# A change to a kernel

A Trainium2 kernel in Tile for eight cores. Each change is traced through the code before it is run; then its result is given, and at the end why.

## The inputs

From the reference program:

~~~python
kernel_name = 'mk_prb_d1_jaxref_r8_70d9e1'
~~~

The reference program's inputs, by name, type and shape, before any split over the cores:

~~~text
L0_attn_hidden_states: bfloat16 [1, 2048, 256]
L0_attn_Wq: bfloat16 [256, 256]
L0_attn_bq: bfloat16 [256]
L0_attn_Wk: bfloat16 [256, 256]
L0_attn_bk: bfloat16 [256]
L0_attn_Wv: bfloat16 [256, 256]
L0_attn_bv: bfloat16 [256]
L0_attn_Wo: bfloat16 [256, 256]
L0_attn_bo: bfloat16 [256]
L0_ffn_router_w: bfloat16 [8, 256]
L0_ffn_gate_w: bfloat16 [8, 176, 256]
L0_ffn_up_w: bfloat16 [8, 176, 256]
L0_ffn_down_w: bfloat16 [8, 256, 176]
~~~

## The kernel

This version passes the check below.

~~~python
import math
import numpy as np
import concourse.bass as bass
import concourse.tile as tile
from concourse import mybir
BF = mybir.dt.bfloat16
F32 = mybir.dt.float32
ACT = mybir.ActivationFunctionType
ALU = mybir.AluOpType
AX = mybir.AxisListType
N_CORES = 8
SEQ, HID, HEADS, HD = 2048, 256, 16, 16
E, I = 8, 176
IC = I // 2
START = math.ceil(0.1 * SEQ)
RECENT = math.ceil(0.25 * SEQ)
TOK = SEQ // N_CORES
SLOT0 = 2
SLOTS = [2, 3, 4, 5, 6, 7]
NKEY = {s: 128 for s in SLOTS}
NKEY[7] = START - 128
FRAC = 0.4375
SPAN = 304.0
GROUP = [list(range(N_CORES))]
EW = 2 * 2 * I + 2 * HID
CON = 128 + 128 + E + 2 + 4
def input_shard_spec():
    cores = ("core_a", "core_b", "hbm")
    return {
        "L0_ffn_gate_w": (cores, None, None),
        "L0_ffn_up_w": (cores, None, None),
        "L0_ffn_down_w": (cores, None, None),
    }
def _tables():
    import ml_dtypes
    theta = 1.0 / 10000.0 ** (np.arange(0, HD, 2, dtype=np.float32) / HD)
    d = np.arange(HD)
    sign = np.where(d % 2 == 0, 1.0, -1.0)
    tab = np.zeros((N_CORES, 128, 3, 2, HD), np.float32)
    p = np.arange(128)
    for r in range(N_CORES):
        for t, tok in enumerate((((r + 10) % 16) * 128 + p, r * TOK + 2 * p, r * TOK + 2 * p + 1)):
            ang = tok.astype(np.float32)[:, None] * theta[d // 2][None, :]
            tab[r, :, t, 0] = np.cos(ang)
            tab[r, :, t, 1] = np.sin(ang) * sign
    con = np.zeros((128, CON), np.float32)
    con[:, :128] = np.eye(128)
    for j in range(4):
        con[32 * j:32 * j + 16, 128 + 32 * j + 16] = -FRAC
        con[32 * j:32 * j + 16, 128 + 32 * j + 17] = -(1.0 - FRAC)
    con[:, 256:256 + E] = np.arange(E)
    row = np.arange(128) % 32
    con[:, 256 + E] = np.where(row == 17, SPAN, 0.0)
    con[:, 257 + E] = np.where(row == 17, 0.0, 3e38)
    return tab.astype(ml_dtypes.bfloat16), con.astype(ml_dtypes.bfloat16)
def kernel(tc: tile.TileContext, ins: dict, outs: list) -> None:
    nc = tc.nc
    x = ins["L0_attn_hidden_states"][0]
    out = outs[0][0]
    tab_np, con_np = _tables()
    tab_d = nc.inline_tensor(tab_np, name="rope")
    con_d = nc.inline_tensor(con_np, name="consts")
    def flat(ap):
        return ap.rearrange("p a b -> p (a b)")
    eng = mybir.EngineType
    with (
        tc.manual_schedule(engines={eng.PE, eng.Activation, eng.DVE, eng.Pool}),
        tc.sbuf_pool(name="big", bufs=1) as sb,
        tc.sbuf_pool(name="work", bufs=2) as wk,
        tc.sbuf_pool(name="pp", bufs=6) as pp,
        tc.psum_pool(name="ps", bufs=3) as ps,
        tc.psum_pool(name="po", bufs=1) as po,
        tc.psum_pool(name="pm", bufs=1) as pm,
    ):
        def spsum(shape, dt, nm):
            return ps.tile(shape, dt, tag="s", name=nm)
        def mpsum(shape, dt, nm):
            return pm.tile(shape, dt, tag="m", name=nm)
        nc.scalar.preload_act_table_set("natural_log_exp_and_others")
        con = sb.tile([128, CON], BF, name="con")
        xs = sb.tile([128, 3, HID], BF, name="xs")
        tab = sb.tile([128, 3, 2, HD], BF, name="tab")
        w_k = sb.tile([128, 2, HID], BF, name="w_k")
        w_q = sb.tile([128, 2, HID], BF, name="w_q")
        w_v = sb.tile([128, 2, HID], BF, name="w_v")
        w_o = sb.tile([128, 2, HID], BF, name="w_o")
        brow = sb.tile([1, 4, HID], BF, name="brow")
        rw = sb.tile([E, HID], BF, name="rw")
        wg = sb.tile([IC, 2, HID], BF, name="wg")
        wu = sb.tile([IC, 2, HID], BF, name="wu")
        wd = sb.tile([128, 2, I], BF, name="wd")
        def wload(eng, dst, nm):
            eng.dma_start(out=dst[:], in_=ins[nm][:, :].rearrange("(t p) d -> p t d", p=128))
        def bload(eng, i, nm):
            eng.dma_start(out=brow[:, i, :], in_=ins[nm][None, :])
        pid = nc.sync.partition_id()
        nc.scalar.dma_start(out=con[:], in_=con_d[:, :])
        wload(nc.scalar, w_k, "L0_attn_Wk")
        kblk = (pid + 10) & 15
        nc.sync.dma_start(out=xs[:, 0, :], in_=x[bass.ds(kblk * 128, 128), :])
        nc.sync.dma_start(out=xs[:, 1:3, :], in_=x[bass.ds(pid * TOK, TOK), :].rearrange("(p t) d -> p t d", t=2))
        nc.sync.dma_start(out=tab[:], in_=tab_d[bass.ds(pid, 1), :, :, :, :].rearrange("o p a b c -> (o p) a b c"))
        wload(nc.scalar, w_q, "L0_attn_Wq")
        wload(nc.scalar, w_v, "L0_attn_Wv")
        bload(nc.gpsimd, 0, "L0_attn_bk")
        bload(nc.gpsimd, 1, "L0_attn_bq")
        bload(nc.gpsimd, 2, "L0_attn_bv")
        nc.sync.dma_start(out=wg[:], in_=ins["L0_ffn_gate_w"][0].rearrange("(c p) d -> p c d", p=IC))
        nc.sync.dma_start(out=wu[:], in_=ins["L0_ffn_up_w"][0].rearrange("(c p) d -> p c d", p=IC))
        nc.sync.dma_start(out=wd[:], in_=ins["L0_ffn_down_w"][0].rearrange("(c p) i -> p c i", p=128))
        nc.gpsimd.dma_start(out=rw[:], in_=ins["L0_ffn_router_w"][:, :])
        bload(nc.gpsimd, 3, "L0_attn_bo")
        wload(nc.sync, w_o, "L0_attn_Wo")
        ident = con[:, 0:128]
        maskc = con[:, 128:256]
        eps = sb.tile([128, 1], F32, name="eps")
        nc.vector.memset(eps[:], 1e-5)
        ones = sb.tile([128, 128], BF, name="ones")
        nc.vector.memset(ones[:], 1.0)
        kpad = sb.tile([128, HEADS, 32], BF, name="kpad")
        nc.vector.memset(kpad[:], 0.0)
        nc.vector.memset(kpad[:, :, 16:18], 1.0)
        qpad = sb.tile([128, 2, HEADS, 32], BF, name="qpad")
        nc.vector.memset(qpad[:], 0.0)
        ew = sb.tile([128, EW], BF, name="ew")
        nc.vector.memset(ew[:, 4 * I:], 0.0)
        vx = sb.tile([128, HEADS, 32], BF, name="vx")
        nc.gpsimd.memset(vx[:], 1.0)
        wop = sb.tile([128, 2, HEADS, 32], BF, name="wop")
        scr = sb.tile([1, 8], BF, name="scr")
        st = sb.tile([128, 3, 6], F32, name="st")
        mv = sb.tile([128, 3, 2], F32, name="mv")
        lnv = sb.tile([128, 3], F32, name="lnv")
        rstd = sb.tile([128, 3], F32, name="rstd")
        xn = sb.tile([128, 3, HID], BF, name="xn")
        def stats(t):
            nc.vector.bn_stats(out=st[:, t, :], in_=xs[:, t, :])
        def aggr(t):
            nc.vector.bn_aggr(out=mv[:, t, :], in_=st[:, t, :])
        def rs(t0, t1):
            nc.scalar.activation(lnv[:, t0:t1], mv[:, t0:t1, 1], ACT.Ln, bias=eps[:])
            nc.scalar.activation(rstd[:, t0:t1], lnv[:, t0:t1], ACT.Exp, scale=-0.5)
        def norm(t):
            nc.vector.tensor_scalar(
                out=xn[:, t, :], in0=xs[:, t, :], scalar1=mv[:, t, 0:1], scalar2=rstd[:, t:t + 1],
                op0=ALU.subtract, op1=ALU.mult,
            )
        def wT(w, nm):
            p = spsum([128, 2, HID], BF, nm + "_ps")
            for hc in range(2):
                for et in range(2):
                    nc.tensor.transpose(p[:, hc, et * 128:(et + 1) * 128], w[:, et, hc * 128:(hc + 1) * 128], ident)
            t = sb.tile([128, 2, HID], BF, name=nm)
            nc.scalar.copy(t[:], p[:])
            return t
        def tok_T(srcs, nm):
            n = len(srcs)
            p = spsum([128, 2, n, 128], BF, nm + "_ps")
            for hc in range(2):
                for k, s in enumerate(srcs):
                    nc.tensor.transpose(p[:, hc, k, :], s[:, hc * 128:(hc + 1) * 128], ident)
            t = sb.tile([128, 2, n, 128], BF, name=nm)
            nc.scalar.copy(t[:], p[:])
            return t
        def project(dst, xt, t, w, b):
            nc.tensor.matmul(dst, lhsT=ones[0:1, :], rhs=brow[0:1, b, :], start=True, stop=False)
            for hc in range(2):
                nc.tensor.matmul(dst, lhsT=xt[:, hc, t, :], rhs=w[:, hc, :], start=False, stop=hc == 1)
        def rope_mul(src, n, t0, k):
            t = wk.tile([128, 2, HEADS, HD], BF, name=f"rope{k}")
            nc.vector.tensor_tensor(
                out=t[:, 0:n], in0=src.rearrange("p n (h d) -> p n h d", d=HD),
                in1=tab[:, t0:t0 + n, k, :][:, :, None, :].broadcast_to([128, n, HEADS, HD]), op=ALU.mult,
            )
            return t
        def rope_add(dst, tt, n):
            u, v, o = (z.rearrange("p n h (d two) -> p n h d two", two=2) for z in (tt[0][:, 0:n], tt[1][:, 0:n], dst))
            for b in range(2):
                nc.vector.tensor_add(o[:, :, :, :, b], u[:, :, :, :, b], v[:, :, :, :, 1 - b])
        wkT = wT(w_k, "wkT")
        stats(0)
        aggr(0)
        rs(0, 1)
        stats(1)
        stats(2)
        norm(0)
        xkT = tok_T([xn[:, 0, :]], "xkT")
        aggr(1)
        aggr(2)
        rs(1, 3)
        norm(1)
        norm(2)
        kps = spsum([128, 1, HID], F32, "kps")
        project(kps[:, 0, :], xkT, 0, wkT, 0)
        wqT = wT(w_q, "wqT")
        xqT = tok_T([xn[:, t, :] for t in (1, 2)], "xqT")
        rope_add(kpad[:, None, :, 0:HD], [rope_mul(kps[:], 1, 0, k) for k in range(2)], 1)
        ktp = spsum([128, 4, 128], BF, "ktp")
        for m in range(4):
            nc.tensor.transpose(ktp[:, m, :], kpad[:, 4 * m:4 * m + 4, :], ident)
        kown = sb.tile([128, 4, 128], BF, name="kown")
        nc.scalar.copy(kown[:, 0:2, :], ktp[:, 0:2, :])
        nc.scalar.copy(kown[:, 2:4, :], ktp[:, 2:4, :])
        qps = spsum([128, 2, HID], F32, "qps")
        for t in range(2):
            project(qps[:, t, :], xqT, t, wqT, 1)
        qr = [rope_mul(qps[:], 2, 1, 0)]
        sown = sb.tile([128, 8], BF, name="sown")
        nc.vector.tensor_reduce(out=sown[:, 0:4], in_=kown[:], axis=AX.X, op=ALU.max)
        nc.vector.tensor_reduce(out=sown[:, 4:8], in_=kown[:], axis=AX.X, op=ALU.min)
        wvT = wT(w_v, "wvT")
        vps = mpsum([128, 1, HID], F32, "vps")
        project(vps[:, 0, :], xkT, 0, wvT, 2)
        nc.scalar.copy(vx[:, :, 0:HD], vps[:, 0, :].rearrange("p (h d) -> p h d", d=HD))
        qr.append(rope_mul(qps[:], 2, 1, 1))
        rope_add(qpad[:, :, :, 0:HD], qr, 2)
        qT = spsum([128, 4, TOK], F32, "qT")
        for m in range(4):
            for t in range(2):
                nc.tensor.matmul(
                    qT[:, m, t * 128:(t + 1) * 128], lhsT=qpad[:, t, 4 * m:4 * m + 4, :], rhs=ident,
                    start=t == 0 and m % 2 == 0, stop=False, skip_group_check=True,
                )
        q0 = sb.tile([128, 4, TOK], BF, name="q0")
        qn = sb.tile([128, 4, TOK], BF, name="qn")
        for a, b in ((0, 2), (2, 0)):
            nc.vector.tensor_copy(q0[:, a:a + 2, :], qT[:, a:a + 2, :])
            nc.scalar.activation(qn[:, b:b + 2, :], qT[:, b:b + 2, :], ACT.Relu, scale=-1.0)
        gup = mpsum([128, 2, 2 * I], BF, "gup")
        for k, w in enumerate((wg, wu)):
            for ic in range(2):
                for hc in range(2):
                    nc.tensor.transpose(
                        gup[:, hc, k * I + ic * IC:k * I + (ic + 1) * IC],
                        w[:, ic, hc * 128:(hc + 1) * 128], con[0:IC, 0:IC],
                    )
        nc.scalar.copy(ew[:, 0:4 * I].rearrange("p (c f) -> p c f", c=2), gup[:])
        dnp = mpsum([IC, 2, HID], BF, "dnp")
        for hc in range(2):
            for ic in range(2):
                nc.tensor.transpose(dnp[:, ic, hc * 128:(hc + 1) * 128], wd[:, hc, ic * IC:(ic + 1) * IC], ident)
        nc.scalar.copy(ew[0:IC, 4 * I:EW].rearrange("p (c f) -> p c f", c=2), dnp[:])
        def gathered(shape, nm):
            return sb.tile([128, N_CORES] + shape, BF, name=nm)
        kall = [gathered([256], f"kall{i}") for i in range(2)]
        vall = [gathered([256], f"vall{i}") for i in range(2)]
        sall = gathered([8], "sall")
        ewa = gathered([4 * I], "ewa")
        ewd = gathered([2 * HID], "ewd")
        parts = [
            (kall[0], flat(kown[:, 0:2, :])), (sall, sown[:]), (vall[0], flat(vx[:, 0:8, :])),
            (kall[1], flat(kown[:, 2:4, :])), (vall[1], flat(vx[:, 8:16, :])),
            (ewa, ew[:, 0:4 * I]), (ewd, ew[:, 4 * I:]),
        ]
        with tc.collective(replica_groups=GROUP, shared_outs=[d[:] for d, _ in parts], sems=len(parts)) as cc:
            incs = [
                cc.remote_dma_broadcast_einops(dst[:], src, remote_sem=s, repeat="R p f -> S p R f")
                for (dst, src), s in zip(parts, cc.sems)
            ]
            for k, ((dst, _), s, inc) in enumerate(zip(parts, cc.sems, incs)):
                cc.wait_inc(s, inc, acquire=[dst[:]])
                nc.gpsimd.memset(scr[0:1, k:k + 1], 0.0)
                if k == 1:
                    nc.gpsimd.memset(wop[:], 0.0)
                    nc.gpsimd.tensor_copy(wop[:, :, :, 0:HD], w_o[:].rearrange("p c (h d) -> p c h d", d=HD))
        kst = sb.tile([128, 2, 4], F32, name="kst")
        nc.vector.tensor_reduce(
            out=kst[:, 0, :], in_=sall[:, SLOT0:, 0:4].rearrange("p r m -> p m r"), axis=AX.X, op=ALU.max)
        nc.vector.tensor_reduce(
            out=kst[:, 1, :], in_=sall[:, SLOT0:, 4:8].rearrange("p r m -> p m r"), axis=AX.X, op=ALU.min)
        nc.vector.tensor_sub(kst[:, 1, :], kst[:, 0, :], kst[:, 1, :])
        qa = [sb.tile([128, TOK], BF, name=f"qa{m}") for m in range(4)]
        def shift(m):
            kd = wk.tile([128, 2, 128], BF, name="kd")
            for k, src in enumerate((q0, qn)):
                nc.vector.tensor_scalar_mul(kd[:, k, :], maskc, kst[:, k, m:m + 1])
                nc.tensor.matmul(
                    qT[:, m, :], lhsT=kd[:, k, :], rhs=src[:, m, :], start=False, stop=k == 1, skip_group_check=True
                )
            nc.vector.tensor_scalar(
                out=qa[m][:], in0=qT[:, m, :], scalar1=con[:, 256 + E:257 + E], scalar2=con[:, 257 + E:258 + E],
                op0=ALU.add, op1=ALU.min,
            )
        otile = {}
        obuf = [sb.tile([128, TOK], BF, name=f"ob{m}") for m in range(4)]
        obT = [sb.tile([128, 8, 32], BF, name=f"obT{k}") for k in range(2)]
        for t in obT:
            nc.gpsimd.memset(t[:], 0.0)
        lmin = sb.tile([128, 4], F32, name="lmin")
        PAIRS = ((2, 3), (4, 5), (6, 7))
        def scores(m, pair):
            s = [spsum([128, 2, 2, TOK], F32, "sc") for _ in range(2)]
            for ci, c in enumerate(pair):
                for j in (2, 3, 0, 1):
                    nc.tensor.matmul(
                        s[j // 2][:, j % 2, ci, :],
                        lhsT=kall[m // 2][32 * j:32 * j + 32, c, (m % 2) * 128:(m % 2 + 1) * 128],
                        rhs=qa[m][32 * j:32 * j + 32, :], start=ci == 0, stop=ci == 1, tile_position=(32 * j, 0),
                        skip_group_check=True,
                    )
            return s
        def exps(s):
            p = []
            for k in range(2):
                t = pp.tile([128, 2, 2, TOK], BF, name="p")
                nc.scalar.activation(
                    t[:].rearrange("p a b c -> p (a b c)"), s[k][:].rearrange("p a b c -> p (a b c)"), ACT.Exp, scale=0.25
                )
                p.append(t)
            return p
        def pv(m, pair, p):
            if m not in otile:
                otile[m] = po.tile([128, TOK], F32, tag="o", name="o")
            o = otile[m]
            for ci, c in enumerate(pair):
                n = NKEY[c]
                for j in range(4):
                    h = 4 * (m % 2) + j
                    nc.tensor.matmul(
                        o[32 * j:32 * j + 32, :], lhsT=vall[m // 2][0:n, c, 32 * h:32 * h + 32],
                        rhs=p[j // 2][0:n, j % 2, ci, :],
                        start=c == SLOTS[0], stop=c == SLOTS[-1], tile_position=(0, 32 * j), skip_group_check=True,
                    )
        def finish_half(m):
            ot = wk.tile([128, 8, 32], F32, name="ot")
            nc.vector.transpose(ot[:].rearrange("p a b -> p (a b)"), otile[m][:])
            rl = wk.tile([128, 8], F32, name="rl")
            nc.vector.tensor_scalar_max(rl[:], ot[:, :, 16], 1e-35)
            nc.vector.tensor_reduce(out=lmin[:, m:m + 1], in_=rl[:], axis=AX.X, op=ALU.min)
            nc.vector.reciprocal(rl[:], rl[:])
            nc.vector.tensor_tensor(
                out=obT[m % 2][:, :, 0:HD], in0=ot[:, :, 0:HD], in1=rl[:, :, None].broadcast_to([128, 8, HD]), op=ALU.mult)
            nc.vector.transpose(obuf[m][:], flat(obT[m % 2][:]))
        fill = []
        def piece(cost):
            def add(fn):
                fill.append((cost, fn))
                return fn
            return add
        rT = sb.tile([128, 2, E], BF, name="rT")
        xrT = sb.tile([128, 2, 2, 128], BF, name="xrT")
        cs = sb.tile([128, E], F32, name="cs")
        lg = sb.tile([128, 2, E], F32, name="lg")
        top = sb.tile([128, 2, 8], F32, name="top")
        idx = sb.tile([128, 2, 8], mybir.dt.uint32, name="idx")
        idxf = sb.tile([128, 2], F32, name="idxf")
        oh = sb.tile([128, 2, E], BF, name="oh")
        dd = sb.tile([128, 2], F32, name="dd")
        wt = sb.tile([128, 2], F32, name="wt")
        ohT = sb.tile([8, 2, 128], BF, name="ohT")
        mask_d = nc.dram_tensor("mask_d", [E, TOK], BF)
        mk = sb.tile([128, E, TOK], BF, name="mk")
        woT = sb.tile([128, 4, HID], BF, name="woT")
        @piece(1)
        def _():
            rtp = mpsum([128, 2, E], BF, "rtp")
            for hc in range(2):
                nc.tensor.transpose(rtp[:, hc, :], rw[:, hc * 128:(hc + 1) * 128], con[0:E, 0:E])
            nc.vector.tensor_copy(rT[:], rtp[:])
        @piece(2)
        def _():
            xrp = mpsum([128, 2, 2, 128], BF, "xrp")
            for hc in range(2):
                for t in range(2):
                    nc.tensor.transpose(xrp[:, hc, t, :], xs[:, 1 + t, hc * 128:(hc + 1) * 128], ident)
            nc.vector.tensor_copy(xrT[:], xrp[:])
        @piece(2)
        def _():
            lgp = mpsum([128, 3, E], F32, "lgp")
            for t in range(2):
                for hc in range(2):
                    nc.tensor.matmul(lgp[:, t, :], lhsT=xrT[:, hc, t, :], rhs=rT[:, hc, :], start=hc == 0, stop=hc == 1)
            for hc in range(2):
                nc.tensor.matmul(lgp[:, 2, :], lhsT=ones[:], rhs=rT[:, hc, :], start=hc == 0, stop=hc == 1)
            nc.vector.tensor_scalar_mul(cs[:], lgp[:, 2, :], -1.0)
            for t in range(2):
                nc.vector.scalar_tensor_tensor(
                    out=lg[:, t, :], in0=cs[:], scalar=mv[:, 1 + t, 0:1], in1=lgp[:, t, :], op0=ALU.mult, op1=ALU.add
                )
            for t in range(2):
                nc.vector.max(out=top[:, t, :], in_=lg[:, t, :])
            for t in range(2):
                nc.vector.max_index(out=idx[:, t, :], in_max=top[:, t, :], in_values=lg[:, t, :])
            nc.vector.tensor_copy(idxf[:], idx[:, :, 0])
            for t in range(2):
                nc.vector.tensor_scalar(
                    out=oh[:, t, :], in0=con[:, 256:256 + E], scalar1=idxf[:, t:t + 1], scalar2=None, op0=ALU.is_equal
                )
            nc.vector.tensor_sub(dd[:], top[:, :, 1], top[:, :, 0])
            nc.vector.tensor_mul(dd[:], dd[:], rstd[:, 1:3])
        @piece(1)
        def _():
            ohp = mpsum([8, 2, 128], BF, "ohp")
            for t in range(2):
                nc.tensor.transpose(ohp[:, t, :], oh[:, t, :], ident)
            nc.vector.tensor_copy(ohT[:], ohp[:])
            nc.sync.dma_start(out=mask_d[:, :], in_=flat(ohT[:]))
            nc.sync.dma_start(out=mk[:], in_=mask_d[:, :][None, :, :].broadcast_to([128, E, TOK]))
        @piece(3)
        def _():
            wop_ps = mpsum([128, 4, HID], BF, "wop_ps")
            for m in range(4):
                for et in range(2):
                    nc.tensor.transpose(wop_ps[:, m, et * 128:(et + 1) * 128], wop[:, et, 4 * m:4 * m + 4, :], ident)
            nc.vector.tensor_copy(woT[:], wop_ps[:])
            nc.scalar.activation(wt[:], dd[:], ACT.Exp)
            nc.vector.tensor_scalar_add(wt[:], wt[:], 1.0)
            nc.vector.reciprocal(wt[:], wt[:])
        xm = [sb.tile([128, 2, TOK], BF, name=f"xm{e}") for e in range(E)]
        def mask_x(e):
            nc.vector.tensor_tensor(
                out=xm[e][:], in0=xqT[:].rearrange("p c t k -> p c (t k)"),
                in1=mk[:, e, :][:, None, :].broadcast_to([128, 2, TOK]), op=ALU.mult,
            )
        actT = sb.tile([128, 2, TOK], BF, name="actT")
        nc.gpsimd.memset(actT[:], 0.0)
        am = [sb.tile([128, 2, TOK], BF, name=f"am{e}") for e in range(E)]
        def mask_a(e):
            nc.vector.tensor_tensor(
                out=am[e][:], in0=actT[:], in1=mk[:, e, :][:, None, :].broadcast_to([128, 2, TOK]), op=ALU.mult)
        gu = {}
        gsb = [sb.tile([128, 2, I], F32, name=f"gsb{t}") for t in range(2)]
        sgs = [sb.tile([128, I], F32, name=f"sg{t}") for t in range(2)]
        def gate_up(t, e):
            if e == 0:
                gu[t] = mpsum([128, 2, I], F32, "gu")
            if t == 0:
                mask_x(e)
            for hc in range(2):
                nc.tensor.matmul(
                    flat(gu[t][:]), lhsT=xm[e][:, hc, t * 128:(t + 1) * 128],
                    rhs=ewa[:, e, hc * 2 * I:(hc + 1) * 2 * I],
                    start=e == 0 and hc == 0, stop=e == E - 1 and hc == 1,
                )
            if e == E - 1:
                nc.vector.tensor_copy(gsb[t][:], gu[t][:])
        def silu_exp(t):
            nc.scalar.activation(sgs[t][:], gsb[t][:, 0, :], ACT.Exp, scale=-1.0)
        def silu(t):
            sg = sgs[t]
            nc.vector.tensor_scalar_add(sg[:], sg[:], 1.0)
            nc.vector.reciprocal(sg[:], sg[:])
            nc.vector.scalar_tensor_tensor(
                out=gsb[t][:, 0, :], in0=gsb[t][:, 0, :], scalar=wt[:, t:t + 1], in1=sg[:], op0=ALU.mult, op1=ALU.mult)
            act = wk.tile([128, I], BF, name="act")
            nc.vector.tensor_mul(act[:], gsb[t][:, 1, :], gsb[t][:, 0, :])
            ap = mpsum([IC, 2, 128], BF, "actp")
            for ic in range(2):
                nc.tensor.transpose(ap[:, ic, :], act[:, ic * IC:(ic + 1) * IC], ident)
            nc.vector.tensor_copy(actT[0:IC, :, t * 128:(t + 1) * 128], ap[:])
        for t in range(2):
            for e in range(E):
                fill.append((2, lambda t=t, e=e: gate_up(t, e)))
        fill.append((0, None))
        fill.append((1, lambda: (silu_exp(0), silu_exp(1))))
        fill.append((0, None))
        fill.append((1, lambda: (silu(0), silu(1))))
        fill.append((0, None))
        ymoe = sb.tile([128, 2, HID], F32, name="ymoe")
        ytile = {}
        def down(e):
            if e == 0:
                ytile["y"] = mpsum([128, 2, HID], F32, "y")
            y = ytile["y"]
            mask_a(e)
            for t in range(2):
                for ic in range(2):
                    nc.tensor.matmul(
                        y[:, t, :], lhsT=am[e][:, ic, t * 128:(t + 1) * 128],
                        rhs=ewd[:, e, ic * HID:(ic + 1) * HID],
                        start=e == 0 and t == 0 and ic == 0, stop=False, skip_group_check=True,
                    )
            if e == E - 1:
                for t in range(2):
                    nc.tensor.matmul(
                        y[:, t, :], lhsT=ones[0:1, :], rhs=brow[0:1, 3, :], start=False, stop=True, skip_group_check=True)
                nc.vector.tensor_add(ymoe[:], y[:], xs[:, 1:3, :])
        for e in range(E):
            fill.append((4, lambda e=e: down(e)))
        def run_fill(budget):
            while fill and budget > 0:
                c, fn = fill.pop(0)
                if fn is None:
                    return
                fn()
                budget -= c
        units = [(m, pair) for m in range(4) for pair in PAIRS]
        shift(0)
        s = scores(*units[0])
        for m in range(1, 4):
            shift(m)
        for u, (m, pair) in enumerate(units):
            p = exps(s)
            run_fill(4 if u else 1)
            if u + 1 < len(units):
                s = scores(*units[u + 1])
            run_fill(3 if u else 0)
            pv(m, pair, p)
            if pair == PAIRS[-1]:
                finish_half(m)
        while fill:
            run_fill(100)
        z = mpsum([128, 2, HID], F32, "z")
        for m in range(4):
            for t in range(2):
                nc.tensor.matmul(
                    z[:, t, :], lhsT=obuf[m][:, t * 128:(t + 1) * 128], rhs=woT[:, m, :],
                    start=m == 0 and t == 0, stop=m == 3, skip_group_check=True,
                )
        res = sb.tile([128, 2, HID], BF, name="res")
        allr = [sb.tile([128, N_CORES, HID], BF, name=f"allr{t}") for t in range(2)]
        nc.vector.tensor_add(res[:, 0, :], z[:, 0, :], ymoe[:, 0, :])
        nc.vector.tensor_add(res[:, 1, :], z[:, 1, :], ymoe[:, 1, :])
        with tc.collective(replica_groups=GROUP, shared_outs=[a[:] for a in allr], sems=2) as cc:
            incs = [
                cc.remote_dma_broadcast_einops(allr[t][:], res[:, t, :], remote_sem=cc.sems[t], repeat="R p f -> S p R f")
                for t in range(2)
            ]
            for t in range(2):
                cc.wait_inc(cc.sems[t], incs[t], acquire=[allr[t][:]])
                nc.gpsimd.memset(scr[0:1, t:t + 1], 0.0)
        o4 = out.rearrange("(r p t) d -> p r t d", p=128, t=2)
        for t in range(2):
            nc.sync.dma_start(out=o4[:, :, t, :], in_=allr[t][:])
~~~

## The check

Each version is built for the chip and then run in the instruction-level simulator with its race detector on. The run must end, and the outputs must be finite and agree with the reference within bounds. A version can fail by a data race, a semaphore race, a deadlock, NaN or inf, wrong values, a read of memory that it has not written, or a refusal by the build. The simulator fills memory that was never written with NaN and refuses most reads of bytes that still belong to an earlier tile. Tile gives a tile its slot at its first write; tiles of one tag take their slots in the order in which the code first writes them, while other ready work may be reordered; a deadlock over slots is found when the kernel is built. The race detector takes semaphore waits and drains, with what follows from them, as order. Queue order serves between TensorE's matmuls and transposes, except in the row-tile case below; on another engine it does not order a compute instruction's write after an earlier compute instruction's read, whatever the distance. It also counts as data races, when nothing orders them, two engines on one PSUM bank and 32-partition quadrant, reads included; two matmuls from different row tiles of one tiling mode into one bank and quadrant; and two Pool instructions in which different Q7 cores both read or both write the same 16 partitions, the cores being counted from each operand's start partition. A wait on an engine's compute instruction covers its earlier compute instructions. Most reads of SBUF or PSUM bytes last written under another tensor's name are refused, padding included.

## Change 1, to the kernel above

~~~diff
--- before.py
+++ after.py
@@ -101,7 +101,7 @@
         nc.sync.dma_start(out=xs[:, 1:3, :], in_=x[bass.ds(pid * TOK, TOK), :].rearrange("(p t) d -> p t d", t=2))
         nc.sync.dma_start(out=tab[:], in_=tab_d[bass.ds(pid, 1), :, :, :, :].rearrange("o p a b c -> (o p) a b c"))
         wload(nc.scalar, w_q, "L0_attn_Wq")
-        wload(nc.scalar, w_v, "L0_attn_Wv")
+        wload(nc.gpsimd, w_v, "L0_attn_Wv")
         bload(nc.gpsimd, 0, "L0_attn_bk")
         bload(nc.gpsimd, 1, "L0_attn_bq")
         bload(nc.gpsimd, 2, "L0_attn_bv")
@@ -145,14 +145,12 @@
                 out=xn[:, t, :], in0=xs[:, t, :], scalar1=mv[:, t, 0:1], scalar2=rstd[:, t:t + 1],
                 op0=ALU.subtract, op1=ALU.mult,
             )
-        def wT(w, nm):
+        def wT_ps(w, nm):
             p = spsum([128, 2, HID], BF, nm + "_ps")
             for hc in range(2):
                 for et in range(2):
                     nc.tensor.transpose(p[:, hc, et * 128:(et + 1) * 128], w[:, et, hc * 128:(hc + 1) * 128], ident)
-            t = sb.tile([128, 2, HID], BF, name=nm)
-            nc.scalar.copy(t[:], p[:])
-            return t
+            return p
         def tok_T(srcs, nm):
             n = len(srcs)
             p = spsum([128, 2, n, 128], BF, nm + "_ps")
@@ -166,66 +164,38 @@
             nc.tensor.matmul(dst, lhsT=ones[0:1, :], rhs=brow[0:1, b, :], start=True, stop=False)
             for hc in range(2):
                 nc.tensor.matmul(dst, lhsT=xt[:, hc, t, :], rhs=w[:, hc, :], start=False, stop=hc == 1)
-        def rope_mul(src, n, t0, k):
-            t = wk.tile([128, 2, HEADS, HD], BF, name=f"rope{k}")
+        def rope_mul(src, t0, k, nm):
+            t = sb.tile([128, HEADS, HD], BF, name=nm)
             nc.vector.tensor_tensor(
-                out=t[:, 0:n], in0=src.rearrange("p n (h d) -> p n h d", d=HD),
-                in1=tab[:, t0:t0 + n, k, :][:, :, None, :].broadcast_to([128, n, HEADS, HD]), op=ALU.mult,
+                out=t[:], in0=src.rearrange("p (h d) -> p h d", d=HD),
+                in1=tab[:, t0, k, :][:, None, :].broadcast_to([128, HEADS, HD]), op=ALU.mult,
             )
             return t
-        def rope_add(dst, tt, n):
-            u, v, o = (z.rearrange("p n h (d two) -> p n h d two", two=2) for z in (tt[0][:, 0:n], tt[1][:, 0:n], dst))
+        def rope_add(dst, tt):
+            u, v, o = (z.rearrange("p h (d two) -> p h d two", two=2) for z in (tt[0][:], tt[1][:], dst))
             for b in range(2):
-                nc.vector.tensor_add(o[:, :, :, :, b], u[:, :, :, :, b], v[:, :, :, :, 1 - b])
-        wkT = wT(w_k, "wkT")
+                nc.vector.tensor_add(o[:, :, :, b], u[:, :, :, b], v[:, :, :, 1 - b])
+        wkT = sb.tile([128, 2, HID], BF, name="wkT")
+        wqT = sb.tile([128, 2, HID], BF, name="wqT")
+        wvT = sb.tile([128, 2, HID], BF, name="wvT")
+        rT = sb.tile([128, 2, E], BF, name="rT")
+        xrT = sb.tile([128, 2, 2, 128], BF, name="xrT")
+        wk_ps = wT_ps(w_k, "wk")
+        nc.scalar.copy(wkT[:], wk_ps[:])
+        wq_ps = wT_ps(w_q, "wq")
         stats(0)
         aggr(0)
         rs(0, 1)
         stats(1)
         stats(2)
-        norm(0)
-        xkT = tok_T([xn[:, 0, :]], "xkT")
         aggr(1)
         aggr(2)
         rs(1, 3)
+        norm(0)
+        nc.vector.tensor_copy(wqT[:], wq_ps[:])
         norm(1)
         norm(2)
-        kps = spsum([128, 1, HID], F32, "kps")
-        project(kps[:, 0, :], xkT, 0, wkT, 0)
-        wqT = wT(w_q, "wqT")
-        xqT = tok_T([xn[:, t, :] for t in (1, 2)], "xqT")
-        rope_add(kpad[:, None, :, 0:HD], [rope_mul(kps[:], 1, 0, k) for k in range(2)], 1)
-        ktp = spsum([128, 4, 128], BF, "ktp")
-        for m in range(4):
-            nc.tensor.transpose(ktp[:, m, :], kpad[:, 4 * m:4 * m + 4, :], ident)
-        kown = sb.tile([128, 4, 128], BF, name="kown")
-        nc.scalar.copy(kown[:, 0:2, :], ktp[:, 0:2, :])
-        nc.scalar.copy(kown[:, 2:4, :], ktp[:, 2:4, :])
-        qps = spsum([128, 2, HID], F32, "qps")
-        for t in range(2):
-            project(qps[:, t, :], xqT, t, wqT, 1)
-        qr = [rope_mul(qps[:], 2, 1, 0)]
-        sown = sb.tile([128, 8], BF, name="sown")
-        nc.vector.tensor_reduce(out=sown[:, 0:4], in_=kown[:], axis=AX.X, op=ALU.max)
-        nc.vector.tensor_reduce(out=sown[:, 4:8], in_=kown[:], axis=AX.X, op=ALU.min)
-        wvT = wT(w_v, "wvT")
-        vps = mpsum([128, 1, HID], F32, "vps")
-        project(vps[:, 0, :], xkT, 0, wvT, 2)
-        nc.scalar.copy(vx[:, :, 0:HD], vps[:, 0, :].rearrange("p (h d) -> p h d", d=HD))
-        qr.append(rope_mul(qps[:], 2, 1, 1))
-        rope_add(qpad[:, :, :, 0:HD], qr, 2)
-        qT = spsum([128, 4, TOK], F32, "qT")
-        for m in range(4):
-            for t in range(2):
-                nc.tensor.matmul(
-                    qT[:, m, t * 128:(t + 1) * 128], lhsT=qpad[:, t, 4 * m:4 * m + 4, :], rhs=ident,
-                    start=t == 0 and m % 2 == 0, stop=False, skip_group_check=True,
-                )
-        q0 = sb.tile([128, 4, TOK], BF, name="q0")
-        qn = sb.tile([128, 4, TOK], BF, name="qn")
-        for a, b in ((0, 2), (2, 0)):
-            nc.vector.tensor_copy(q0[:, a:a + 2, :], qT[:, a:a + 2, :])
-            nc.scalar.activation(qn[:, b:b + 2, :], qT[:, b:b + 2, :], ACT.Relu, scale=-1.0)
+        wv_ps = wT_ps(w_v, "wv")
         gup = mpsum([128, 2, 2 * I], BF, "gup")
         for k, w in enumerate((wg, wu)):
             for ic in range(2):
@@ -234,12 +204,103 @@
                         gup[:, hc, k * I + ic * IC:k * I + (ic + 1) * IC],
                         w[:, ic, hc * 128:(hc + 1) * 128], con[0:IC, 0:IC],
                     )
+        xkT = tok_T([xn[:, 0, :]], "xkT")
+        nc.scalar.copy(wvT[:], wv_ps[:])
+        kps = spsum([128, HID], F32, "kps")
+        project(kps[:], xkT, 0, wkT, 0)
+        xqT = tok_T([xn[:, t, :] for t in (1, 2)], "xqT")
+        vps = po.tile([128, HID], F32, tag="o", name="vps")
+        project(vps[:], xkT, 0, wvT, 2)
+        nc.scalar.copy(vx[:, :, 0:HD], vps[:].rearrange("p (h d) -> p h d", d=HD))
         nc.scalar.copy(ew[:, 0:4 * I].rearrange("p (c f) -> p c f", c=2), gup[:])
+        rope_add(kpad[:, :, 0:HD], [rope_mul(kps[:], 0, k, f"kr{k}") for k in range(2)])
+        qps = spsum([128, 2, HID], F32, "qps")
+        project(qps[:, 0, :], xqT, 0, wqT, 1)
+        ktp = spsum([128, 4, 128], BF, "ktp")
+        for m in range(4):
+            nc.tensor.transpose(ktp[:, m, :], kpad[:, 4 * m:4 * m + 4, :], ident)
+        kown = sb.tile([128, 4, 128], BF, name="kown")
+        nc.scalar.copy(kown[:, 0:2, :], ktp[:, 0:2, :])
+        nc.scalar.copy(kown[:, 2:4, :], ktp[:, 2:4, :])
+        project(qps[:, 1, :], xqT, 1, wqT, 1)
+        qr = [[rope_mul(qps[:, 0, :], 1, k, f"qr0{k}") for k in range(2)]]
+        sown = sb.tile([128, 8], BF, name="sown")
+        nc.vector.tensor_reduce(out=sown[:, 0:4], in_=kown[:], axis=AX.X, op=ALU.max)
+        nc.vector.tensor_reduce(out=sown[:, 4:8], in_=kown[:], axis=AX.X, op=ALU.min)
+        qr.append([rope_mul(qps[:, 1, :], 2, k, f"qr1{k}") for k in range(2)])
+        for t in range(2):
+            rope_add(qpad[:, t, :, 0:HD], qr[t])
         dnp = mpsum([IC, 2, HID], BF, "dnp")
         for hc in range(2):
             for ic in range(2):
                 nc.tensor.transpose(dnp[:, ic, hc * 128:(hc + 1) * 128], wd[:, hc, ic * IC:(ic + 1) * IC], ident)
         nc.scalar.copy(ew[0:IC, 4 * I:EW].rearrange("p (c f) -> p c f", c=2), dnp[:])
+        xrp = spsum([128, 2, 2, 128], BF, "xrp")
+        for hc in range(2):
+            for t in range(2):
+                nc.tensor.transpose(xrp[:, hc, t, :], xs[:, 1 + t, hc * 128:(hc + 1) * 128], ident)
+        nc.scalar.copy(xrT[:], xrp[:])
+        rtp = mpsum([128, 2, E], BF, "rtp")
+        for hc in range(2):
+            nc.tensor.transpose(rtp[:, hc, :], rw[:, hc * 128:(hc + 1) * 128], con[0:E, 0:E])
+        nc.scalar.copy(rT[:], rtp[:])
+        qT = spsum([128, 4, TOK], F32, "qT")
+        qpos = [0, 2, 1, 3]
+        q0 = sb.tile([128, 4, TOK], BF, name="q0")
+        qn = sb.tile([128, 4, TOK], BF, name="qn")
+        def q_T(m):
+            for t in range(2):
+                nc.tensor.matmul(
+                    qT[:, qpos[m], t * 128:(t + 1) * 128], lhsT=qpad[:, t, 4 * m:4 * m + 4, :], rhs=ident,
+                    start=t == 0 and m < 2, stop=False, skip_group_check=True,
+                )
+        q_T(0)
+        q_T(1)
+        nc.scalar.copy(q0[:, 0, :], qT[:, 0, :])
+        nc.scalar.activation(qn[:, 0, :], qT[:, 0, :], ACT.Relu, scale=-1.0)
+        lgp = mpsum([128, 3, E], F32, "lgp")
+        for t in range(2):
+            for hc in range(2):
+                nc.tensor.matmul(lgp[:, t, :], lhsT=xrT[:, hc, t, :], rhs=rT[:, hc, :], start=hc == 0, stop=hc == 1)
+        for hc in range(2):
+            nc.tensor.matmul(lgp[:, 2, :], lhsT=ones[:], rhs=rT[:, hc, :], start=hc == 0, stop=hc == 1)
+        q_T(2)
+        q_T(3)
+        cs = sb.tile([128, E], F32, name="cs")
+        lg = sb.tile([128, 2, E], F32, name="lg")
+        top = sb.tile([128, 2, 8], F32, name="top")
+        idx = sb.tile([128, 2, 8], mybir.dt.uint32, name="idx")
+        idxf = sb.tile([128, 2], F32, name="idxf")
+        oh = sb.tile([128, 2, E], BF, name="oh")
+        dd = sb.tile([128, 2], F32, name="dd")
+        wt = sb.tile([128, 2], F32, name="wt")
+        ohT = sb.tile([8, 2, 128], BF, name="ohT")
+        mask_d = nc.dram_tensor("mask_d", [E, TOK], BF)
+        mk = sb.tile([128, E, TOK], BF, name="mk")
+        def router_top():
+            nc.vector.tensor_scalar_mul(cs[:], lgp[:, 2, :], -1.0)
+            for t in range(2):
+                nc.vector.scalar_tensor_tensor(
+                    out=lg[:, t, :], in0=cs[:], scalar=mv[:, 1 + t, 0:1], in1=lgp[:, t, :], op0=ALU.mult, op1=ALU.add
+                )
+            for t in range(2):
+                nc.vector.max(out=top[:, t, :], in_=lg[:, t, :])
+            for t in range(2):
+                nc.vector.max_index(out=idx[:, t, :], in_max=top[:, t, :], in_values=lg[:, t, :])
+        def router_mask():
+            nc.vector.tensor_copy(idxf[:], idx[:, :, 0])
+            for t in range(2):
+                nc.vector.tensor_scalar(
+                    out=oh[:, t, :], in0=con[:, 256:256 + E], scalar1=idxf[:, t:t + 1], scalar2=None, op0=ALU.is_equal
+                )
+            ohp = mpsum([8, 2, 128], BF, "ohp")
+            for t in range(2):
+                nc.tensor.transpose(ohp[:, t, :], oh[:, t, :], ident)
+            nc.vector.tensor_copy(ohT[:], ohp[:])
+            nc.sync.dma_start(out=mask_d[:, :], in_=flat(ohT[:]))
+            nc.sync.dma_start(out=mk[:], in_=mask_d[:, :][None, :, :].broadcast_to([128, E, TOK]))
+            nc.vector.tensor_sub(dd[:], top[:, :, 1], top[:, :, 0])
+            nc.vector.tensor_mul(dd[:], dd[:], rstd[:, 1:3])
         def gathered(shape, nm):
             return sb.tile([128, N_CORES] + shape, BF, name=nm)
         kall = [gathered([256], f"kall{i}") for i in range(2)]
@@ -264,6 +325,7 @@
                     nc.gpsimd.memset(wop[:], 0.0)
                     nc.gpsimd.tensor_copy(wop[:, :, :, 0:HD], w_o[:].rearrange("p c (h d) -> p c h d", d=HD))
         kst = sb.tile([128, 2, 4], F32, name="kst")
+        router_top()
         nc.vector.tensor_reduce(
             out=kst[:, 0, :], in_=sall[:, SLOT0:, 0:4].rearrange("p r m -> p m r"), axis=AX.X, op=ALU.max)
         nc.vector.tensor_reduce(
@@ -275,10 +337,10 @@
             for k, src in enumerate((q0, qn)):
                 nc.vector.tensor_scalar_mul(kd[:, k, :], maskc, kst[:, k, m:m + 1])
                 nc.tensor.matmul(
-                    qT[:, m, :], lhsT=kd[:, k, :], rhs=src[:, m, :], start=False, stop=k == 1, skip_group_check=True
+                    qT[:, qpos[m], :], lhsT=kd[:, k, :], rhs=src[:, m, :], start=False, stop=k == 1, skip_group_check=True
                 )
             nc.vector.tensor_scalar(
-                out=qa[m][:], in0=qT[:, m, :], scalar1=con[:, 256 + E:257 + E], scalar2=con[:, 257 + E:258 + E],
+                out=qa[m][:], in0=qT[:, qpos[m], :], scalar1=con[:, 256 + E:257 + E], scalar2=con[:, 257 + E:258 + E],
                 op0=ALU.add, op1=ALU.min,
             )
         otile = {}
@@ -288,10 +350,10 @@
             nc.gpsimd.memset(t[:], 0.0)
         lmin = sb.tile([128, 4], F32, name="lmin")
         PAIRS = ((2, 3), (4, 5), (6, 7))
-        def scores(m, pair):
+        def scores(m, pair, order=(2, 3, 0, 1)):
             s = [spsum([128, 2, 2, TOK], F32, "sc") for _ in range(2)]
             for ci, c in enumerate(pair):
-                for j in (2, 3, 0, 1):
+                for j in order:
                     nc.tensor.matmul(
                         s[j // 2][:, j % 2, ci, :],
                         lhsT=kall[m // 2][32 * j:32 * j + 32, c, (m % 2) * 128:(m % 2 + 1) * 128],
@@ -331,175 +393,116 @@
             nc.vector.tensor_tensor(
                 out=obT[m % 2][:, :, 0:HD], in0=ot[:, :, 0:HD], in1=rl[:, :, None].broadcast_to([128, 8, HD]), op=ALU.mult)
             nc.vector.transpose(obuf[m][:], flat(obT[m % 2][:]))
-        fill = []
-        def piece(cost):
-            def add(fn):
-                fill.append((cost, fn))
-                return fn
-            return add
-        rT = sb.tile([128, 2, E], BF, name="rT")
-        xrT = sb.tile([128, 2, 2, 128], BF, name="xrT")
-        cs = sb.tile([128, E], F32, name="cs")
-        lg = sb.tile([128, 2, E], F32, name="lg")
-        top = sb.tile([128, 2, 8], F32, name="top")
-        idx = sb.tile([128, 2, 8], mybir.dt.uint32, name="idx")
-        idxf = sb.tile([128, 2], F32, name="idxf")
-        oh = sb.tile([128, 2, E], BF, name="oh")
-        dd = sb.tile([128, 2], F32, name="dd")
-        wt = sb.tile([128, 2], F32, name="wt")
-        ohT = sb.tile([8, 2, 128], BF, name="ohT")
-        mask_d = nc.dram_tensor("mask_d", [E, TOK], BF)
-        mk = sb.tile([128, E, TOK], BF, name="mk")
         woT = sb.tile([128, 4, HID], BF, name="woT")
-        @piece(1)
-        def _():
-            rtp = mpsum([128, 2, E], BF, "rtp")
-            for hc in range(2):
-                nc.tensor.transpose(rtp[:, hc, :], rw[:, hc * 128:(hc + 1) * 128], con[0:E, 0:E])
-            nc.vector.tensor_copy(rT[:], rtp[:])
-        @piece(2)
-        def _():
-            xrp = mpsum([128, 2, 2, 128], BF, "xrp")
-            for hc in range(2):
-                for t in range(2):
-                    nc.tensor.transpose(xrp[:, hc, t, :], xs[:, 1 + t, hc * 128:(hc + 1) * 128], ident)
-            nc.vector.tensor_copy(xrT[:], xrp[:])
-        @piece(2)
-        def _():
-            lgp = mpsum([128, 3, E], F32, "lgp")
-            for t in range(2):
-                for hc in range(2):
-                    nc.tensor.matmul(lgp[:, t, :], lhsT=xrT[:, hc, t, :], rhs=rT[:, hc, :], start=hc == 0, stop=hc == 1)
-            for hc in range(2):
-                nc.tensor.matmul(lgp[:, 2, :], lhsT=ones[:], rhs=rT[:, hc, :], start=hc == 0, stop=hc == 1)
-            nc.vector.tensor_scalar_mul(cs[:], lgp[:, 2, :], -1.0)
-            for t in range(2):
-                nc.vector.scalar_tensor_tensor(
-                    out=lg[:, t, :], in0=cs[:], scalar=mv[:, 1 + t, 0:1], in1=lgp[:, t, :], op0=ALU.mult, op1=ALU.add
-                )
-            for t in range(2):
-                nc.vector.max(out=top[:, t, :], in_=lg[:, t, :])
-            for t in range(2):
-                nc.vector.max_index(out=idx[:, t, :], in_max=top[:, t, :], in_values=lg[:, t, :])
-            nc.vector.tensor_copy(idxf[:], idx[:, :, 0])
-            for t in range(2):
-                nc.vector.tensor_scalar(
-                    out=oh[:, t, :], in0=con[:, 256:256 + E], scalar1=idxf[:, t:t + 1], scalar2=None, op0=ALU.is_equal
-                )
-            nc.vector.tensor_sub(dd[:], top[:, :, 1], top[:, :, 0])
-            nc.vector.tensor_mul(dd[:], dd[:], rstd[:, 1:3])
-        @piece(1)
-        def _():
-            ohp = mpsum([8, 2, 128], BF, "ohp")
-            for t in range(2):
-                nc.tensor.transpose(ohp[:, t, :], oh[:, t, :], ident)
-            nc.vector.tensor_copy(ohT[:], ohp[:])
-            nc.sync.dma_start(out=mask_d[:, :], in_=flat(ohT[:]))
-            nc.sync.dma_start(out=mk[:], in_=mask_d[:, :][None, :, :].broadcast_to([128, E, TOK]))
-        @piece(3)
-        def _():
+        xm = [sb.tile([128, 2, TOK], BF, name=f"xm{e}") for e in range(E)]
+        actT = sb.tile([128, 2, TOK], BF, name="actT")
+        nc.gpsimd.memset(actT[:], 0.0)
+        am = [[sb.tile([128, 2, 128], BF, name=f"am{t}{e}") for e in range(E)] for t in range(2)]
+        gsb = [sb.tile([128, 2, I], F32, name=f"gsb{t}") for t in range(2)]
+        sgs = [sb.tile([128, I], F32, name=f"sg{t}") for t in range(2)]
+        ymoe = sb.tile([128, 2, HID], F32, name="ymoe")
+        act = [sb.tile([128, I], BF, name=f"act{t}") for t in range(2)]
+        gu = {}
+        def wo_T():
             wop_ps = mpsum([128, 4, HID], BF, "wop_ps")
             for m in range(4):
                 for et in range(2):
                     nc.tensor.transpose(wop_ps[:, m, et * 128:(et + 1) * 128], wop[:, et, 4 * m:4 * m + 4, :], ident)
             nc.vector.tensor_copy(woT[:], wop_ps[:])
+        def top_weight():
             nc.scalar.activation(wt[:], dd[:], ACT.Exp)
             nc.vector.tensor_scalar_add(wt[:], wt[:], 1.0)
             nc.vector.reciprocal(wt[:], wt[:])
-        xm = [sb.tile([128, 2, TOK], BF, name=f"xm{e}") for e in range(E)]
-        def mask_x(e):
-            nc.vector.tensor_tensor(
-                out=xm[e][:], in0=xqT[:].rearrange("p c t k -> p c (t k)"),
-                in1=mk[:, e, :][:, None, :].broadcast_to([128, 2, TOK]), op=ALU.mult,
+        def mask_x():
+            for e in range(E):
+                nc.vector.tensor_tensor(
+                    out=xm[e][:], in0=xqT[:].rearrange("p c t k -> p c (t k)"),
+                    in1=mk[:, e, :][:, None, :].broadcast_to([128, 2, TOK]), op=ALU.mult,
+                )
+        def mask_a(t):
+            for e in range(E):
+                nc.vector.tensor_tensor(
+                    out=am[t][e][:], in0=actT[:, :, t * 128:(t + 1) * 128],
+                    in1=mk[:, e, t * 128:(t + 1) * 128][:, None, :].broadcast_to([128, 2, 128]), op=ALU.mult)
+        def gate_up(t, e, hc):
+            if e == 0 and hc == 0:
+                gu[t] = mpsum([128, 2, I], F32, "gu")
+            nc.tensor.matmul(
+                flat(gu[t][:]), lhsT=xm[e][:, hc, t * 128:(t + 1) * 128],
+                rhs=ewa[:, e, hc * 2 * I:(hc + 1) * 2 * I],
+                start=e == 0 and hc == 0, stop=e == E - 1 and hc == 1,
             )
-        actT = sb.tile([128, 2, TOK], BF, name="actT")
-        nc.gpsimd.memset(actT[:], 0.0)
-        am = [sb.tile([128, 2, TOK], BF, name=f"am{e}") for e in range(E)]
-        def mask_a(e):
-            nc.vector.tensor_tensor(
-                out=am[e][:], in0=actT[:], in1=mk[:, e, :][:, None, :].broadcast_to([128, 2, TOK]), op=ALU.mult)
-        gu = {}
-        gsb = [sb.tile([128, 2, I], F32, name=f"gsb{t}") for t in range(2)]
-        sgs = [sb.tile([128, I], F32, name=f"sg{t}") for t in range(2)]
-        def gate_up(t, e):
-            if e == 0:
-                gu[t] = mpsum([128, 2, I], F32, "gu")
-            if t == 0:
-                mask_x(e)
-            for hc in range(2):
-                nc.tensor.matmul(
-                    flat(gu[t][:]), lhsT=xm[e][:, hc, t * 128:(t + 1) * 128],
-                    rhs=ewa[:, e, hc * 2 * I:(hc + 1) * 2 * I],
-                    start=e == 0 and hc == 0, stop=e == E - 1 and hc == 1,
-                )
-            if e == E - 1:
+            if e == E - 1 and hc == 1:
                 nc.vector.tensor_copy(gsb[t][:], gu[t][:])
-        def silu_exp(t):
-            nc.scalar.activation(sgs[t][:], gsb[t][:, 0, :], ACT.Exp, scale=-1.0)
         def silu(t):
             sg = sgs[t]
+            nc.scalar.activation(sg[:], gsb[t][:, 0, :], ACT.Exp, scale=-1.0)
             nc.vector.tensor_scalar_add(sg[:], sg[:], 1.0)
             nc.vector.reciprocal(sg[:], sg[:])
             nc.vector.scalar_tensor_tensor(
                 out=gsb[t][:, 0, :], in0=gsb[t][:, 0, :], scalar=wt[:, t:t + 1], in1=sg[:], op0=ALU.mult, op1=ALU.mult)
-            act = wk.tile([128, I], BF, name="act")
-            nc.vector.tensor_mul(act[:], gsb[t][:, 1, :], gsb[t][:, 0, :])
-            ap = mpsum([IC, 2, 128], BF, "actp")
+            nc.vector.tensor_mul(act[t][:], gsb[t][:, 1, :], gsb[t][:, 0, :])
+        def act_T(t):
+            if t == 0:
+                gu["y"] = mpsum([128, 2, HID], F32, "y")
+            ap = gu["y"][0:IC, 1, :].bitcast(BF)
             for ic in range(2):
-                nc.tensor.transpose(ap[:, ic, :], act[:, ic * IC:(ic + 1) * IC], ident)
-            nc.vector.tensor_copy(actT[0:IC, :, t * 128:(t + 1) * 128], ap[:])
-        for t in range(2):
-            for e in range(E):
-                fill.append((2, lambda t=t, e=e: gate_up(t, e)))
-        fill.append((0, None))
-        fill.append((1, lambda: (silu_exp(0), silu_exp(1))))
-        fill.append((0, None))
-        fill.append((1, lambda: (silu(0), silu(1))))
-        fill.append((0, None))
-        ymoe = sb.tile([128, 2, HID], F32, name="ymoe")
-        ytile = {}
-        def down(e):
-            if e == 0:
-                ytile["y"] = mpsum([128, 2, HID], F32, "y")
-            y = ytile["y"]
-            mask_a(e)
-            for t in range(2):
-                for ic in range(2):
-                    nc.tensor.matmul(
-                        y[:, t, :], lhsT=am[e][:, ic, t * 128:(t + 1) * 128],
-                        rhs=ewd[:, e, ic * HID:(ic + 1) * HID],
-                        start=e == 0 and t == 0 and ic == 0, stop=False, skip_group_check=True,
-                    )
-            if e == E - 1:
-                for t in range(2):
-                    nc.tensor.matmul(
-                        y[:, t, :], lhsT=ones[0:1, :], rhs=brow[0:1, 3, :], start=False, stop=True, skip_group_check=True)
-                nc.vector.tensor_add(ymoe[:], y[:], xs[:, 1:3, :])
-        for e in range(E):
-            fill.append((4, lambda e=e: down(e)))
+                nc.tensor.transpose(ap[:, ic * 128:(ic + 1) * 128], act[t][:, ic * IC:(ic + 1) * IC], ident)
+            nc.vector.tensor_copy(
+                actT[0:IC, :, t * 128:(t + 1) * 128], ap[:, 0:256].rearrange("p (c k) -> p c k", c=2))
+            mask_a(t)
+        def down(t, e, ic):
+            y = gu["y"]
+            nc.tensor.matmul(
+                y[:, t, :], lhsT=am[t][e][:, ic, :], rhs=ewd[:, e, ic * HID:(ic + 1) * HID],
+                start=e == 0 and ic == 0, stop=False, skip_group_check=True,
+            )
+            if e == E - 1 and ic == 1:
+                nc.tensor.matmul(
+                    y[:, t, :], lhsT=ones[0:1, :], rhs=brow[0:1, 3, :], start=False, stop=True, skip_group_check=True)
+                nc.vector.tensor_add(ymoe[:, t, :], y[:, t, :], xs[:, 1 + t, :])
+        fill = []
+        def pieces(*fns):
+            fill.extend(fns)
+        ei = [(e, k) for e in range(E) for k in range(2)]
+        pieces(*[(1, lambda e=e, k=k: gate_up(0, e, k)) for e, k in ei])
+        pieces(*[(1, lambda e=e, k=k: gate_up(1, e, k)) for e, k in ei[:5]])
+        pieces((0, lambda: silu(0)))
+        pieces(*[(1, lambda e=e, k=k: gate_up(1, e, k)) for e, k in ei[5:]])
+        pieces((2, lambda: act_T(0)), (0, lambda: silu(1)))
+        pieces(*[(1, lambda e=e, k=k: down(0, e, k)) for e, k in ei])
+        pieces((2, lambda: act_T(1)))
+        pieces(*[(1, lambda e=e, k=k: down(1, e, k)) for e, k in ei])
         def run_fill(budget):
             while fill and budget > 0:
                 c, fn = fill.pop(0)
-                if fn is None:
-                    return
                 fn()
                 budget -= c
         units = [(m, pair) for m in range(4) for pair in PAIRS]
         shift(0)
         s = scores(*units[0])
-        for m in range(1, 4):
-            shift(m)
+        shift(1)
+        router_mask()
+        shift(2)
+        shift(3)
         for u, (m, pair) in enumerate(units):
             p = exps(s)
-            run_fill(4 if u else 1)
+            if u >= 3:
+                run_fill(4)
             if u + 1 < len(units):
                 s = scores(*units[u + 1])
-            run_fill(3 if u else 0)
+            if u == 0:
+                top_weight()
+            if u == 1:
+                wo_T()
+            if u >= 3:
+                run_fill(4)
             pv(m, pair, p)
             if pair == PAIRS[-1]:
                 finish_half(m)
-        while fill:
-            run_fill(100)
+            if u == 2:
+                mask_x()
+        run_fill(1000)
         z = mpsum([128, 2, HID], F32, "z")
         for m in range(4):
             for t in range(2):
~~~

### Trace

1. The hunks, in the diff's order.
 - `w_v` is loaded from the gpsimd queue.
 - `wT` becomes `wT_ps`, which returns the PSUM tile (tag "s") uncopied.
 - `rope_mul` and `rope_add` drop the n axis, and the rope tiles move from `wk` to `sb` under six names.
 - The front is reordered. The early `kps`…`qT` block is deleted, including the loop `for a, b in ((0, 2), (2, 0))` that filled `q0` and `qn`. `gup` (tag "m") moves earlier.
 - A new middle is added: `vps` in tag "o", `qps` by halves, `xrp`/`rtp`, `qT` through `qpos = [0, 2, 1, 3]`, `lgp`, `router_top` and `router_mask`.
 - `router_top()` is called after the collective. `shift` indexes `qT[:, qpos[m], :]`. `scores` gains an `order` argument.
 - The MoE pieces are rewritten: `am[t][e]`, `act_T` inside `y`, and `down(t, e, ic)`. The fill budget and unit loop change.

2. The `w_v` load. Only the issuing queue changes; destination and source are the same, with no cast. The wait on its completion follows from the tile, as for the `brow` rows already on that queue. This closes.

3. Tag "s" has 3 slots. The order of first writes is wk_ps, wq_ps, wv_ps, xkT_ps, kps, xqT_ps, qps, ktp, xrp, qT, then pairs of sc. Can an in-order engine block on its own later work?
 - xkT_ps takes wk_ps's slot, freed by `nc.scalar.copy(wkT[:], wk_ps[:])`, first on ACT.
 - kps needs `nc.vector.tensor_copy(wqT[:], wq_ps[:])`, which on DVE follows `norm(0)`. That needs only `rs(0, 1)`.
 - xqT_ps needs the xkT copy, whose transposes are already issued.
 - qps needs the `wvT` copy, which on ACT follows the xkT copy; ktp needs the two `kr` multiplies; xrp needs the xqT copy; qT needs the `kown` copies, all issued earlier.
 - The first two sc tiles take the qps and xrp slots while qT keeps the third. The next pair needs `exps` and `shift(3)`, both issued before.
 No cycle appears.

4. Tag "m" has one slot: gup, dnp, rtp, lgp, ohp, wop_ps, gu0, gu1, y, z. lgp is last read in `router_top`, before `router_mask` writes ohp. gu0 is last read at `gate_up(0, 7, 1)`, before gu1 starts. `act_T(0)` first writes y after every `gate_up(1, …)` in `fill`. `z` follows `run_fill(1000)`. Each tile is at most 2 KiB (wop_ps is 4·256·2 = 2048 bytes). `vps` in tag "o" is read by the `vx` copy before the first `o`. All close.

5. `act_T` inside `y`. Do the transposes destroy a partial sum? The Trainium skill's PSUM page states that a 2-byte transpose clears the bank's written-bits as a first matmul does and overwrites, each element landing at its own address where, as here, the step is 1 and every run is even and starts on a 4-byte boundary. `act_T(0)` precedes all of `down(0)`. `act_T(1)` follows the last `down(0, 7, 1)`, whose bias row has finished the sum in `y[:, 0, :]`; clearing bits leaves the data. `act_T(1)` writes bytes of `y[:, 1, :]`, which is not accumulating yet. `down(1, 0, 0)` then starts with start=True. The DVE read of `y[:, 0, :]` and the PE writes share a bank, and the tile dependency tracking serializes two engines there. The numbers hold.

6. `qT` flags. The tile is 4·256·4 = 4096 bytes, two banks; positions 0 and 1 lie in the first, 2 and 3 in the second. m=0 goes to position 0 with start at t=0. m=1 goes to position 2 with start at t=0. m=2 goes to position 1 with start False: the bits of those columns were cleared by m=0, so it overwrites. m=3 goes to position 3 likewise. For the shift matmuls start is False on set bits, so they add. This is right.

7. The copies out of `qT`. After `q_T(1)` the code has `nc.scalar.copy(q0[:, 0, :], qT[:, 0, :])` and `nc.scalar.activation(qn[:, 0, :], qT[:, 0, :], ACT.Relu, scale=-1.0)`. Both write index 0 of a `[128, 4, TOK]` tile, bytes 0 to 511 of 2048 per partition. Who writes indices 1, 2 and 3?
 - The removed loop wrote all four, in halves `a:a + 2` and `b:b + 2`.
 - After `q_T(2)` and `q_T(3)` the added lines go straight to `cs`, `lg` and the router tiles. None names `q0` or `qn`.
 - `shift(m)` is in a hunk that replaces only the two `qT` index lines. Around it the offset is 62 lines (275 to 337), which matches the earlier 61 plus the one `router_top()` line, so no copy was inserted there.
 - `router_top`, `router_mask` and the unit loop do not mention either tile.

8. The reads. `shift(m)` runs `rhs=src[:, m, :]` for `src` in `(q0, qn)`.
 - m=0 reads index 0, which is written.
 - m=1 (called after `scores(*units[0])`) reads `q0[:, 1, :]`, bytes 512 to 1023, never written under that name.
 - m=2 and m=3 (the last trip) read bytes 1024 to 2047 the same way.
 `q0` and `qn` are `sb` tiles with bufs=1 and one allocation each, so no earlier write of the same tile covers these bytes. The read happens on every schedule.

9. The remaining places. `mask_x` runs at u=2 and `fill` begins at u=3, so `xm` is written before `gate_up` reads it. `top_weight` at u=0 follows `dd` in `router_mask`. `am[t][e]` is written in `mask_a(t)` inside `act_T(t)`, before `down(t, …)`. `actT` partitions 88 to 127 come from the Pool memset. SBUF growth is nil: six rope tiles of 512 bytes replace four of 1024.

10. Forecast. No slot cycle, bank conflict or illegal operand appears. One fault is certain: the matmuls of `shift(1)` read `q0` and `qn` slices that nothing has written. The simulator would meet NaN fill there, and the read of unwritten memory comes before any output turns bad.

Verdict before the run: it reads memory that it has not written, or goes out of bounds (chance of passing: 3 in 100).

### Result

The version read memory that it had not written, or went out of bounds.

~~~text
concourse.bass_interp.WorkerFailure: Worker process crashed during simulation: 1 (exit code 1), 3 (exit code 1), 4 (exit code 1), 5 (exit code 1), 6 (exit code 1), 8 (exit code 1)
Worker 1 raised RuntimeError: Attempt to read data for sbuf tensor q0_285 (id: 46) accessed memory that's uninitialized
(The other workers' errors are in this exception's `raised`, and on stderr.)
~~~

## Trying a fix

Steps 7 and 8 found this fault. The message's `q0_285` is the `q0` tile, and its uninitialized read is the `rhs=src[:, m, :]` of `shift` for m above 0. The repair must fill indices 1 to 3 of `q0` and `qn` from `qT` at `qpos[m]`, after `q_T(3)` and before `shift(0)`.

~~~diff
--- before.py
+++ after.py
@@ -267,4 +267,7 @@
         q_T(2)
         q_T(3)
+        for m in range(1, 4):
+            nc.scalar.copy(q0[:, m, :], qT[:, qpos[m], :])
+            nc.scalar.activation(qn[:, m, :], qT[:, qpos[m], :], ACT.Relu, scale=-1.0)
         cs = sb.tile([128, E], F32, name="cs")
         lg = sb.tile([128, 2, E], F32, name="lg")
~~~

The loop writes all the missing slices, and `qpos[m]` picks the head group that `q_T(m)` placed there. Six more ACT reads of `qT` follow its last `q_T` write and precede the shift matmuls; Tile orders the engines on those banks. ACT waits only for PE work issued earlier, so no slot cycle arises, and no tile is added. The remaining risk is a second fault later in the rewritten MoE part, chiefly the bitcast transposes inside `y`. Chance of passing: 85 in 100.

The patched version passed the check.

The run confirms that filling the missing slices closes the fault; it tests no hunk alone, and the patched version was not run on a chip. The patch cures the fault and keeps the change. The cause's "must fill indices 1 to 3 [...] after `q_T(3)` and before `shift(0)`" is too strict: index `m` may be filled any time after `q_T(m)` and before the matmuls of `shift(m)`.

## Why change 1 failed

The deciding rule, that bytes which nothing has written may not be read, comes from the check. Before the change the loop `for a, b in ((0, 2), (2, 0))` protected these lines: its two trips filled both halves of `q0` and of `qn`. On a chip (not run) the shift rows for m=1 to 3 would be built from whatever bytes lay there. A finite constant per query cancels in the softmax, but NaN, overflow or underflow does not, so the harm is real and depends on the leftovers.

The trace in hindsight. The forecast was right. Steps 7 and 8 decided it, and their byte ranges recount correctly. The line-offset check in step 7 (61, then 62) also recounts, so its claim about the lines of `shift` that the diff leaves out rested on arithmetic. The patched version passing bears out, for the simulator, that the slot order of step 3, the single "m" slot of step 4, the transposes inside `y` of step 5 and the `qpos` flags of step 6 bring no fault. For a chip those are not run.

To carry over. When a reordering replaces a loop that filled a whole tile by per-index copies, list every index that the later reads use and find a writer for each one under that tile's name.
